# DLRM tower kernel: six one-hot tables instead of seven, a trimmed Gram block, the last layer's dot product moved to the Vector engine, and a reordered start-up

A Trainium2 kernel in raw Bass, reviewed for correctness before it was run.

## The reference

~~~python
import numpy as np
import jax
import jax.numpy as jnp
def _softmax(x, axis=-1):
    return jax.nn.softmax(x, axis=axis)
def _gelu(x):
    return jax.nn.gelu(x, approximate=True)
def _silu(x):
    return jax.nn.silu(x)
def _sigmoid(x):
    return jax.nn.sigmoid(x)
def _layernorm(x, axis=-1, eps=1e-05):
    m = jnp.mean(x, axis=axis, keepdims=True)
    v = jnp.var(x, axis=axis, keepdims=True)
    return (x - m) / jnp.sqrt(v + eps)
def _scatter_add(tgt, idx, src, axis=0):
    return tgt.at[idx].add(src)
def _segment_sum(src, seg, n):
    return jax.ops.segment_sum(src, seg, n)
kernel_name = 'mk_dlrm_tower_d1_rec_r8_521570'
def setup_inputs(seed: int=0):
    np.random.seed(seed)
    _w = jnp.asarray
    def _rec_inputs():
        import jax
        import jax.numpy as jnp
        _tk = jax.random.key(seed)
        ids = jnp.stack([jax.random.randint(jax.random.fold_in(_tk, 200 + f), (2048,), 0, v, jnp.int32) for f, v in enumerate([125000, 1250, 12500, 1000, 1250, 12500, 12500, 12500, 1000, 1250, 1000, 12500, 1000, 1250, 1000, 1000, 1250, 12500, 1250, 12500, 1250, 1000, 12500, 1250, 1250, 1250])], axis=1)
        tbl_0 = 0.05 * jax.random.normal(jax.random.fold_in(_tk, 500 + 0), (125000, 128), jnp.float32)
        tbl_1 = 0.05 * jax.random.normal(jax.random.fold_in(_tk, 500 + 1), (1250, 128), jnp.float32)
        tbl_2 = 0.05 * jax.random.normal(jax.random.fold_in(_tk, 500 + 2), (12500, 128), jnp.float32)
        tbl_3 = 0.05 * jax.random.normal(jax.random.fold_in(_tk, 500 + 3), (1000, 128), jnp.float32)
        tbl_4 = 0.05 * jax.random.normal(jax.random.fold_in(_tk, 500 + 4), (1250, 128), jnp.float32)
        tbl_5 = 0.05 * jax.random.normal(jax.random.fold_in(_tk, 500 + 5), (12500, 128), jnp.float32)
        tbl_6 = 0.05 * jax.random.normal(jax.random.fold_in(_tk, 500 + 6), (12500, 128), jnp.float32)
        tbl_7 = 0.05 * jax.random.normal(jax.random.fold_in(_tk, 500 + 7), (12500, 128), jnp.float32)
        tbl_8 = 0.05 * jax.random.normal(jax.random.fold_in(_tk, 500 + 8), (1000, 128), jnp.float32)
        tbl_9 = 0.05 * jax.random.normal(jax.random.fold_in(_tk, 500 + 9), (1250, 128), jnp.float32)
        tbl_10 = 0.05 * jax.random.normal(jax.random.fold_in(_tk, 500 + 10), (1000, 128), jnp.float32)
        tbl_11 = 0.05 * jax.random.normal(jax.random.fold_in(_tk, 500 + 11), (12500, 128), jnp.float32)
        tbl_12 = 0.05 * jax.random.normal(jax.random.fold_in(_tk, 500 + 12), (1000, 128), jnp.float32)
        tbl_13 = 0.05 * jax.random.normal(jax.random.fold_in(_tk, 500 + 13), (1250, 128), jnp.float32)
        tbl_14 = 0.05 * jax.random.normal(jax.random.fold_in(_tk, 500 + 14), (1000, 128), jnp.float32)
        tbl_15 = 0.05 * jax.random.normal(jax.random.fold_in(_tk, 500 + 15), (1000, 128), jnp.float32)
        tbl_16 = 0.05 * jax.random.normal(jax.random.fold_in(_tk, 500 + 16), (1250, 128), jnp.float32)
        tbl_17 = 0.05 * jax.random.normal(jax.random.fold_in(_tk, 500 + 17), (12500, 128), jnp.float32)
        tbl_18 = 0.05 * jax.random.normal(jax.random.fold_in(_tk, 500 + 18), (1250, 128), jnp.float32)
        tbl_19 = 0.05 * jax.random.normal(jax.random.fold_in(_tk, 500 + 19), (12500, 128), jnp.float32)
        tbl_20 = 0.05 * jax.random.normal(jax.random.fold_in(_tk, 500 + 20), (1250, 128), jnp.float32)
        tbl_21 = 0.05 * jax.random.normal(jax.random.fold_in(_tk, 500 + 21), (1000, 128), jnp.float32)
        tbl_22 = 0.05 * jax.random.normal(jax.random.fold_in(_tk, 500 + 22), (12500, 128), jnp.float32)
        tbl_23 = 0.05 * jax.random.normal(jax.random.fold_in(_tk, 500 + 23), (1250, 128), jnp.float32)
        tbl_24 = 0.05 * jax.random.normal(jax.random.fold_in(_tk, 500 + 24), (1250, 128), jnp.float32)
        tbl_25 = 0.05 * jax.random.normal(jax.random.fold_in(_tk, 500 + 25), (1250, 128), jnp.float32)
        _rk = jax.random.fold_in(_tk, 7)
        r_dense_proj = -0.000520686 + 1.00062 * jax.random.normal(jax.random.fold_in(_rk, 101), (2048, 128), jnp.float32)
        W_top1 = 0.0405887 * jax.random.normal(jax.random.fold_in(_tk, 801), (607, 512), jnp.float32)
        W_top2 = 0.0441942 * jax.random.normal(jax.random.fold_in(_tk, 802), (512, 256), jnp.float32)
        W_top3 = 0.0625 * jax.random.normal(jax.random.fold_in(_tk, 803), (256, 1), jnp.float32)
        b_top1 = jnp.zeros((512,), jnp.float32)
        b_top2 = jnp.zeros((256,), jnp.float32)
        return (r_dense_proj, ids, tbl_0, tbl_1, tbl_2, tbl_3, tbl_4, tbl_5, tbl_6, tbl_7, tbl_8, tbl_9, tbl_10, tbl_11, tbl_12, tbl_13, tbl_14, tbl_15, tbl_16, tbl_17, tbl_18, tbl_19, tbl_20, tbl_21, tbl_22, tbl_23, tbl_24, tbl_25, W_top1, b_top1, W_top2, b_top2, W_top3)
    r_dense_proj, ids, tbl_0, tbl_1, tbl_2, tbl_3, tbl_4, tbl_5, tbl_6, tbl_7, tbl_8, tbl_9, tbl_10, tbl_11, tbl_12, tbl_13, tbl_14, tbl_15, tbl_16, tbl_17, tbl_18, tbl_19, tbl_20, tbl_21, tbl_22, tbl_23, tbl_24, tbl_25, W_top1, b_top1, W_top2, b_top2, W_top3 = _rec_inputs()
    def _L0_rec_setup():
        import jax, jax.numpy as jnp
        import numpy as np
        key = jax.random.key(seed)
        k1, k2 = jax.random.split(key)
        B, N_SPARSE, D = (2048, 26, 128)
        dense_proj = jax.random.normal(k1, (B, D), dtype=jnp.float32)
        sparse_embs = jax.random.normal(k2, (B, N_SPARSE, D), dtype=jnp.float32)
        return {'dense_proj': dense_proj, 'sparse_embs': sparse_embs}
    _L0_rec_all = _L0_rec_setup()
    _L0_rec_in = {k: v for k, v in _L0_rec_all.items() if k in ()}
    del _L0_rec_all
    return {'r_dense_proj': r_dense_proj, 'ids': ids, 'tbl_0': tbl_0, 'tbl_1': tbl_1, 'tbl_2': tbl_2, 'tbl_3': tbl_3, 'tbl_4': tbl_4, 'tbl_5': tbl_5, 'tbl_6': tbl_6, 'tbl_7': tbl_7, 'tbl_8': tbl_8, 'tbl_9': tbl_9, 'tbl_10': tbl_10, 'tbl_11': tbl_11, 'tbl_12': tbl_12, 'tbl_13': tbl_13, 'tbl_14': tbl_14, 'tbl_15': tbl_15, 'tbl_16': tbl_16, 'tbl_17': tbl_17, 'tbl_18': tbl_18, 'tbl_19': tbl_19, 'tbl_20': tbl_20, 'tbl_21': tbl_21, 'tbl_22': tbl_22, 'tbl_23': tbl_23, 'tbl_24': tbl_24, 'tbl_25': tbl_25, 'W_top1': W_top1, 'b_top1': b_top1, 'W_top2': W_top2, 'b_top2': b_top2, 'W_top3': W_top3}
def reference(r_dense_proj, ids, tbl_0, tbl_1, tbl_2, tbl_3, tbl_4, tbl_5, tbl_6, tbl_7, tbl_8, tbl_9, tbl_10, tbl_11, tbl_12, tbl_13, tbl_14, tbl_15, tbl_16, tbl_17, tbl_18, tbl_19, tbl_20, tbl_21, tbl_22, tbl_23, tbl_24, tbl_25, W_top1, b_top1, W_top2, b_top2, W_top3):
    import jax
    import jax.numpy as jnp
    def _L0_rec_ref(dense_proj, sparse_embs):
        import jax, jax.numpy as jnp
        import numpy as np
        all_vecs = jnp.concatenate([dense_proj[:, None, :], sparse_embs], axis=1)
        n = all_vecs.shape[1]
        interactions = jnp.einsum('bnd,bmd->bnm', all_vecs, all_vecs)
        rows, cols = np.triu_indices(n, k=1)
        interact_flat = interactions[:, rows, cols]
        return jnp.concatenate([dense_proj, interact_flat], axis=1)
    e = jnp.stack([tbl_0[ids[:, 0]], tbl_1[ids[:, 1]], tbl_2[ids[:, 2]], tbl_3[ids[:, 3]], tbl_4[ids[:, 4]], tbl_5[ids[:, 5]], tbl_6[ids[:, 6]], tbl_7[ids[:, 7]], tbl_8[ids[:, 8]], tbl_9[ids[:, 9]], tbl_10[ids[:, 10]], tbl_11[ids[:, 11]], tbl_12[ids[:, 12]], tbl_13[ids[:, 13]], tbl_14[ids[:, 14]], tbl_15[ids[:, 15]], tbl_16[ids[:, 16]], tbl_17[ids[:, 17]], tbl_18[ids[:, 18]], tbl_19[ids[:, 19]], tbl_20[ids[:, 20]], tbl_21[ids[:, 21]], tbl_22[ids[:, 22]], tbl_23[ids[:, 23]], tbl_24[ids[:, 24]], tbl_25[ids[:, 25]]], axis=1)
    z = _L0_rec_ref(r_dense_proj, e)
    z = z.reshape(z.shape[0], -1)
    h = jnp.concatenate([z, r_dense_proj], axis=1)
    h = jnp.maximum(h @ W_top1 + b_top1, 0.0)
    h = jnp.maximum(h @ W_top2 + b_top2, 0.0)
    y = h @ W_top3
    return y
_drawn_inputs = setup_inputs
def setup_inputs(seed=0):
    import zlib
    import numpy as np
    out = dict(_drawn_inputs(seed))
    spreads = {'b_top1': (0.0, 0.1), 'b_top2': (0.0, 0.1)}
    factors = {}
    for name, (base, spread) in spreads.items():
        noise = np.random.default_rng([zlib.crc32(name.encode()), seed]).standard_normal(out[name].shape)
        drawn = base * np.exp(spread * noise) if base else spread * noise
        out[name] = jnp.asarray(drawn.astype(out[name].dtype))
    for name, factor in factors.items():
        out[name] = (out[name] * factor).astype(out[name].dtype)
    return out
~~~

## The kernel before

This version passed the check below.

~~~python
from contextlib import ExitStack
import concourse.bass as bass
from concourse import mybir
F32 = mybir.dt.float32
F32R = mybir.dt.float32r
I32 = mybir.dt.int32
ACT = mybir.ActivationFunctionType
ALU = mybir.AluOpType
P = 128
BATCH, D = 2048, 128
NT = 26
NV = NT + 1
HOT = (3, 8, 10, 12, 14, 15, 21)
COLD = tuple(t for t in range(NT) if t not in HOT)
ROWS_HOT = 1000
KT = 8
KP = ROWS_HOT // KT
NH, NC = len(HOT), len(COLD)
CHUNK, TILES, PAIR = 512, 4, 256
CHUNKS = BATCH // CHUNK
GB = 4
STEP_TABLES = [range(q, min(q + GB, NC)) for q in range(0, NC, GB)]
TB = len(STEP_TABLES)
J = 4
GROUPS = CHUNK // J
GT = GROUPS // TILES
GG = 4
STEPS = GT // GG
NPAIR = NV * (NV - 1) // 2
ZK = 3
ZP = NPAIR // ZK
H1, H2 = 512, 256
M1, M2 = H1 // P, H2 // P
TRI = [range(m, min(m + 4, NV)) for m in range(1, NV, 4)]
NTRI = len(TRI)
TRI_EVEN, TRI_ODD = (NTRI + 1) // 2, NTRI // 2
NS = 32
HALF = KT // 2
HALVES = 2 * NH
SLOTS = (0,) + tuple(1 + t for t in HOT) + tuple(1 + t for t in COLD)
def pair_rows():
    rows = []
    for m in range(1, NV):
        for n in range(m):
            a, b = sorted((SLOTS[n], SLOTS[m]))
            rows.append(D + a * NV - a * (a + 1) // 2 + b - a - 1)
    return rows
def hot_half(s):
    return 7 * (s // 8) + s % 8 if s % 8 < 7 else None
MLP_ITEMS = [("z", 0), ("z", 1), ("z", 2), ("h1", 0), ("h1", 1), ("h1", 2), ("h1", 3),
             ("h2", 0), ("h2", 1), ("y", 0)]
SPREAD = (1, 2, 3, 5, 7, 9, 11, 13, 14, 15)
def mlp_plan(last):
    plan = {s: [] for s in range(TILES * STEPS)}
    if not last:
        for u in range(2):
            for s, item in zip(SPREAD, MLP_ITEMS):
                plan[2 * STEPS * u + s].append((u, *item))
    else:
        for u in range(2):
            for s, item in zip((0, 1, 1, 2, 3, 4, 5, 6, 7, 8), MLP_ITEMS):
                plan[STEPS * u + s].append((u, *item))
        plan[2 * STEPS].append(("triangle", None, None))
        for s, item in zip((2, 3, 4, 5, 7, 9, 11, 13, 14, 15), MLP_ITEMS):
            plan[2 * STEPS + s].append(("half 0", *item))
    return plan
NOTHING = {s: [] for s in range(TILES * STEPS)}
def unit_of(c, unit):
    if unit in (0, 1):
        return 2 * (c - 1) + unit, slice(2 * unit, 2 * unit + 2), slice(0, GROUPS), c
    h = int(unit[-1])
    return 2 * (CHUNKS - 1) + h, slice(0, J), slice(h * GROUPS // 2, (h + 1) * GROUPS // 2), CHUNKS + h
def dlrm_kernel(nc, idx, ids_rows, dense_t, hot_tables, cold_tables, w1_pairs, w1_dense, b1, w2, b2, w3, out):
    ctx = ExitStack()
    with ctx:
        def sb(name, shape, dt=F32):
            return ctx.enter_context(nc.sbuf_tensor(name, shape, dt))
        def sem(name):
            return ctx.enter_context(nc.semaphore(name))
        ident = sb("ident", [P, P])
        row_no_i = sb("row_no_i", [P, KT], I32)
        row_no = sb("row_no", [P, KT])
        idx_sb = sb("idx_sb", [P, TILES, NC], I32)
        ids_b = sb("ids_b", [P, 2, PAIR], I32)
        tab_hi = sb("tab_hi", [P, NH, KT, D], F32R)
        tab_lo = sb("tab_lo", [P, NH, KT, D], F32R)
        onehot = sb("onehot", [P, 2, HALF, PAIR], F32R)
        rows = sb("rows", [P, 2, NC, D])
        X = sb("X", [P, TILES, P * NS])
        G = sb("G", [P, NV - 1, GROUPS])
        Zt = sb("Zt", [P, J, NPAIR])
        dense_x = sb("dense_x", [P, CHUNK])
        dense_m = sb("dense_m", [P, CHUNK])
        z_hi = sb("z_hi", [P, ZK + 1, PAIR], F32R)
        z_lo = sb("z_lo", [P, ZK + 1, PAIR], F32R)
        w1_hi = sb("w1_hi", [P, ZK + 1, H1], F32R)
        w1_lo = sb("w1_lo", [P, ZK + 1, H1], F32R)
        w2_sb = sb("w2_sb", [P, M1, H2])
        w3_sb = sb("w3_sb", [P, M2])
        b1_sb = sb("b1_sb", [P, M1])
        b2_sb = sb("b2_sb", [P, M2])
        h1 = sb("h1", [P, M1, PAIR])
        h2 = sb("h2", [P, M2, PAIR])
        y_sb = sb("y_sb", [1, PAIR])
        def hot_raw(q):
            return X[:, 2 + q // 4, (q % 4) * KT * D:(q % 4 + 1) * KT * D]
        g_flat = G[:, :, :].rearrange("p m g -> p (m g)")
        w1_raw = g_flat[:, 0:(ZK + 2) * H1].rearrange("p (k n) -> p k n", k=ZK + 2)
        ps_ids = ctx.enter_context(nc.psum_tensor("ps_ids", [P, 2, PAIR], F32))
        ps_hot = ctx.enter_context(nc.psum_tensor("ps_hot", [P, 512], F32))
        ps_xt = ctx.enter_context(nc.psum_tensor("ps_xt", [P, 2, GB * P], F32))
        ps_g = ctx.enter_context(nc.psum_tensor("ps_g", [P, 2, 512], F32))
        ps_m = ctx.enter_context(nc.psum_tensor("ps_m", [P, 2, 512], F32))
        def dense_of(unit, js, gs):
            src = dense_m if unit in (0, 1) else dense_x
            return src[:, :].rearrange("p (j g) -> p j g", j=J)[:, js, gs]
        def by_member(z, js):
            return z[:, ZK, :].rearrange("p (j g) -> p j g", j=js.stop - js.start)
        def pack_triangle(copy, i, gn):
            for o, m in enumerate(TRI[i]):
                off = m * (m - 1) // 2
                last = copy(Zt[0:gn, :, off:off + m],
                            ps_m[0:gn, i % 2, o * P:(o + 1) * P].rearrange("p (j n) -> p j n", j=J)[:, :, 0:m])
            return last
        idx_loaded = [sem(f"idx_loaded_{t}") for t in range(TILES)]
        gathered = [[sem(f"gathered_{r}_{b}") for b in range(TB)] for r in range(2)]
        ids_loaded = [sem(f"ids_loaded_{h}") for h in range(2)]
        ids_used = sem("ids_used")
        hot_loaded = [sem(f"hot_loaded_{q}") for q in range(NH)]
        slots_free = sem("slots_free")
        w1_loaded = sem("w1_loaded")
        small_loaded = sem("small_loaded")
        dense_x_loaded = sem("dense_x_loaded")
        dense_m_loaded = sem("dense_m_loaded")
        ident_zero = sem("ident_zero")
        ident_ready = sem("ident_ready")
        pad_ready = sem("pad_ready")
        iota_ready = sem("iota_ready")
        row_no_ready = sem("row_no_ready")
        hot_hi_ready = sem("hot_hi_ready")
        hot_ready = sem("hot_ready")
        wd_ready = sem("wd_ready")
        w_hi_ready = sem("w_hi_ready")
        w_ready = sem("w_ready")
        onehot_ready = sem("onehot_ready")
        onehot_used = sem("onehot_used")
        hot_in_x = sem("hot_in_x")
        dense_in_x = sem("dense_in_x")
        xt_done = sem("xt_done")
        xt_in_x = sem("xt_in_x")
        gram_done = sem("gram_done")
        gram_in_g = sem("gram_in_g")
        tri_done = sem("tri_done")
        zt_even = sem("zt_even")
        zt_odd = sem("zt_odd")
        z_done = sem("z_done")
        z_hi_ready = sem("z_hi_ready")
        z_ready = sem("z_ready")
        zd_ready = sem("zd_ready")
        h1_done = sem("h1_done")
        h1_ready = sem("h1_ready")
        h2_done = sem("h2_done")
        h2_ready = sem("h2_ready")
        y_done = sem("y_done")
        y_ready = sem("y_ready")
        y_free = sem("y_free")
        stored = sem("stored")
        block = ctx.enter_context(nc.Block())
        @block.sync
        def _(sp):
            def load_ids(c, m):
                pair, q = 2 * c + m // NH, m % NH
                if isinstance(c, int) and 2 * NH * c + m < 2:
                    pass
                else:
                    sp.wait_ge(ids_used, 2 * NH * c + m - 1)
                sp.dma_start(ids_b[0:KP, m % 2:m % 2 + 1, :],
                             ids_rows[bass.ds(pair, 1), q:q + 1, :].broadcast_to([KP, 1, PAIR])
                             ).then_inc(ids_loaded[m % 2], 16)
            def store(c, unit):
                U, js, gs, _ = unit_of(c, unit)
                sp.wait_ge(y_ready, U + 1)
                chunk_no = c - 1 if unit in (0, 1) else CHUNKS - 1
                rows_out = out[bass.ds(chunk_no * CHUNK, CHUNK), :].rearrange("(j g) o -> o j g", j=J)
                sp.dma_start(rows_out[:, js, gs],
                             y_sb[0:1, :].rearrange("o (j g) -> o j g", j=js.stop - js.start)).then_inc(stored, 16)
                sp.wait_ge(stored, 16 * (U + 1))
                sp.sem_inc(y_free, 1)
            def load_idx(k, t):
                sp.dma_start(idx_sb[:, t, :], idx[:, bass.ds(k, 1), :].rearrange("p o q -> p (o q)")
                             ).then_inc(idx_loaded[t], 16)
            def load_dense_x(c):
                sp.dma_start(dense_x[:, :], dense_t[:, bass.ds(c * CHUNK, CHUNK)]).then_inc(dense_x_loaded, 16)
            for t in range(TILES):
                load_idx(t, t)
            for q in range(NH):
                sp.dma_start(hot_raw(q)[0:KP, :], hot_tables[q].rearrange("(p k) d -> p (k d)", k=KT)
                             ).then_inc(hot_loaded[q], 16)
                if q < 2:
                    load_ids(0, q)
            load_dense_x(0)
            sp.sem_inc(y_free, 1)
            for m in range(2, 5):
                load_ids(0, m)
            sp.dma_start(w1_raw[0:ZP, 0:ZK, :], w1_pairs.rearrange("(k p) n -> p k n", p=ZP)).then_inc(w1_loaded, 16)
            sp.dma_start(w1_raw[:, ZK:ZK + 2, :], w1_dense.rearrange("(k p) n -> p k n", p=P)).then_inc(w1_loaded, 16)
            load_ids(0, 5)
            sp.dma_start(w2_sb[:, :, :], w2.rearrange("(k p) n -> p k n", p=P)).then_inc(small_loaded, 16)
            load_ids(0, 6)
            sp.dma_start(w3_sb[:, :], w3.rearrange("(k p) o -> p (k o)", p=P), allow_slow_non_contiguous=True).then_inc(small_loaded, 16)
            sp.dma_start(b1_sb[:, :], b1.rearrange("(k p) -> p k", p=P), allow_slow_non_contiguous=True).then_inc(small_loaded, 16)
            sp.dma_start(b2_sb[:, :], b2.rearrange("(k p) -> p k", p=P), allow_slow_non_contiguous=True).then_inc(small_loaded, 16)
            for m in range(NH, NH + 2):
                load_ids(0, m)
            def next_idx(c, t):
                sp.wait_ge(xt_done, TB * (TILES * c + t + 1))
                load_idx(TILES * (c + 1) + t, t)
            def chunk(c, first, last):
                for i in range(2 * NH if not last else NH - 2):
                    load_ids(c, NH + 2 + i)
                    if not last:
                        if i == 1:
                            next_idx(c, 0)
                        if i == 3:
                            sp.wait_ge(dense_in_x, 4 * c + 4)
                            load_dense_x(c + 1)
                        if i == 5:
                            next_idx(c, 1)
                        if i == 8 and not first:
                            store(c, 0)
                        if i == 9:
                            next_idx(c, 2)
                        if i == 10:
                            if not first:
                                sp.wait_ge(zd_ready, 2 * c)
                            sp.dma_start(dense_m[:, :], dense_t[:, bass.ds(c * CHUNK, CHUNK)]).then_inc(dense_m_loaded, 16)
                        if i == 12:
                            next_idx(c, 3)
                if not first:
                    if last:
                        store(c, 0)
                    store(c, 1)
            chunk(0, True, False)
            with sp.Fori(1, CHUNKS - 1) as c:
                chunk(c, False, False)
            chunk(CHUNKS - 1, False, True)
            store(CHUNKS, "half 0")
            store(CHUNKS, "half 1")
        @block.gpsimd
        def _(pool):
            pool.iota(row_no_i[:, :], pattern=[[1, KT]], base=0, channel_multiplier=KT).then_inc(iota_ready, 1)
            def gather_tile(c, t, first):
                k = TILES * c + t
                r = t % 2
                for q in range(NC):
                    if q % GB == 0 and not (first and t < 2):
                        pool.wait_ge(xt_done, TB * (k - 2) + q // GB + 1)
                    if q == 0:
                        pool.wait_ge(idx_loaded[t], 16 * (c + 1))
                    if q % GB == 0 and not first:
                        pool.sem_inc(slots_free, 1)
                    pool.indirect_dma_start(rows[:, r, q, :], None, cold_tables[q],
                                            bass.IndirectOffsetOnAxis(ap=idx_sb[:, t, q:q + 1], axis=0)
                                            ).then_inc(gathered[r][q // GB], 16)
            def chunk(c, first, last):
                for t in range(TILES):
                    if first and t == 0:
                        gather_tile(c, t, first)
                        pool.memset(ident[:, :], 0.0).then_inc(ident_zero, 1)
                        pool.wait_ge(ident_zero, 1)
                        pool.affine_select(out=ident[:, :], in_=ident[:, :], compare_op=ALU.not_equal, fill=1.0,
                                           base=0, pattern=[[-1, P]], channel_multiplier=1).then_inc(ident_ready, 1)
                    else:
                        gather_tile(c, t, first)
            chunk(0, True, False)
            with pool.Fori(1, CHUNKS - 1) as c:
                chunk(c, False, False)
            chunk(CHUNKS - 1, False, True)
        @block.tensor
        def _(pe):
            def hot_step(pair, half):
                q, part = half // 2, half % 2
                n = NH * pair + q
                pe.wait_ge(onehot_ready, HALVES * pair + half + 1)
                if part == 0:
                    pe.wait_ge(hot_in_x, n)
                for k in range(HALF):
                    for w in (tab_hi, tab_lo):
                        last = nc.tensor.matmul(ps_hot[:, 0:PAIR], w[0:KP, q, part * HALF + k, :],
                                                onehot[0:KP, part, k, :],
                                                start=(part == 0 and k == 0 and w is tab_hi),
                                                stop=(part == 1 and k == HALF - 1 and w is tab_lo))
                last.then_inc(onehot_used, 1)
            def turn_step(c, t, b, first_use):
                bank = (TB * t + b) % 2
                done = TB * (TILES * c + t) + b
                pe.wait_ge(gathered[t % 2][b], 16 * len(STEP_TABLES[b]) * (2 * c + t // 2 + 1))
                if not first_use:
                    pe.wait_ge(xt_in_x, done - 1)
                for i, q in enumerate(STEP_TABLES[b]):
                    last = nc.tensor.transpose(ps_xt[:, bank, i * P:(i + 1) * P], rows[:, t % 2, q, :], ident[:, :])
                last.then_inc(xt_done, 1)
            def gram_step(c, t, b, first_use):
                k = TILES * c + t
                bank = b % 2
                if b == 0:
                    pe.wait_ge(hot_in_x, NH * (2 * c + t // 2 + 1))
                    pe.wait_ge(dense_in_x, 2 * (2 * c + t // 2 + 1))
                    pe.wait_ge(xt_in_x, TB * (k + 1))
                if not first_use:
                    pe.wait_ge(gram_in_g, STEPS * k + b - 1)
                for i in range(GG):
                    at = (GG * b + i) * J * NS
                    four = X[:, t, at:at + J * NS]
                    last = nc.tensor.matmul(ps_g[:, bank, i * J * NV:(i + 1) * J * NV], four,
                                            four.rearrange("p (j n) -> p j n", n=NS)[:, :, 0:NV], start=True, stop=True)
                last.then_inc(gram_done, 1)
            def triangle(units, runs, gs, grams):
                pe.wait_ge(gram_in_g, grams)
                for i, ms in enumerate(TRI):
                    if i >= 2:
                        pe.wait_ge((zt_even, zt_odd)[i % 2], (TRI_EVEN, TRI_ODD)[i % 2] * runs + i // 2)
                    elif units is not None:
                        pe.wait_ge((h2_ready, y_ready)[i], (M2, 1)[i] * units)
                    for o, m in enumerate(ms):
                        last = nc.tensor.transpose(ps_m[0:gs.stop - gs.start, i % 2, o * P:(o + 1) * P], G[:, m - 1, gs],
                                                   ident[:, :])
                    last.then_inc(tri_done, 1)
            def three_passes(acc, w_hi, w_lo, x_hi, x_lo, rows_k, start, stop):
                nc.tensor.matmul(acc, w_hi(rows_k), x_hi(rows_k), start=start, stop=False)
                nc.tensor.matmul(acc, w_hi(rows_k), x_lo(rows_k), start=False, stop=False)
                return nc.tensor.matmul(acc, w_lo(rows_k), x_hi(rows_k), start=False, stop=stop)
            def mlp_item(c, unit, what, i):
                U, js, gs, runs = unit_of(c, unit)
                bank = MLP_ITEMS.index((what, i)) % 2
                gn = gs.stop - gs.start
                if what == "z":
                    pe.wait_ge(zt_even, TRI_EVEN * runs)
                    pe.wait_ge(zt_odd, TRI_ODD * runs)
                    if i == 0 and unit == 1:
                        pe.wait_ge(h2_ready, M2 * U)
                    elif i == 1 and unit == 1:
                        pe.wait_ge(y_ready, U)
                    elif i == 2:
                        pe.wait_ge(z_ready, ZK * U + 1)
                    for jj, j in enumerate(range(js.start, js.stop)):
                        last = nc.tensor.transpose(ps_m[0:ZP, bank, jj * gn:(jj + 1) * gn],
                                                   Zt[0:gn, j, i * ZP:(i + 1) * ZP], ident[0:gn, 0:gn])
                    last.then_inc(z_done, 1)
                elif what == "h1":
                    pe.wait_ge(z_ready, ZK * U + ZK)
                    pe.wait_ge(zd_ready, U + 1)
                    if i >= 2:
                        pe.wait_ge(h1_ready, M1 * U + i - 1)
                    cols = slice(i * P, (i + 1) * P)
                    for k in (ZK, 0, 1, 2):
                        kp = P if k == ZK else ZP
                        last = three_passes(ps_m[:, bank, 0:PAIR],
                                            lambda r: w1_hi[0:r, k, cols], lambda r: w1_lo[0:r, k, cols],
                                            lambda r: z_hi[0:r, k, :], lambda r: z_lo[0:r, k, :],
                                            kp, k == ZK, k == ZK - 1)
                    last.then_inc(h1_done, 1)
                elif what == "h2":
                    pe.wait_ge(h1_ready, M1 * U + M1)
                    cols = slice(i * P, (i + 1) * P)
                    for k in range(M1):
                        last = nc.tensor.matmul(ps_m[:, bank, 0:PAIR], w2_sb[:, k, cols], h1[:, k, :],
                                                start=(k == 0), stop=(k == M1 - 1))
                    last.then_inc(h2_done, 1)
                else:
                    pe.wait_ge(h2_ready, M2 * U + M2)
                    for k in range(M2):
                        last = nc.tensor.matmul(ps_m[0:1, bank, 0:PAIR], w3_sb[:, k:k + 1], h2[:, k, :],
                                                start=(k == 0), stop=(k == M2 - 1))
                    last.then_inc(y_done, 1)
            def chunk(c, first, last):
                plan = mlp_plan(last) if not first else NOTHING
                for t in range(TILES):
                    for b in range(STEPS):
                        s = STEPS * (t % 2) + b
                        gram_step(c, t, b, first and t == 0 and b < 2)
                        turn = b - (STEPS - TB)
                        if turn >= 0 and not (last and t == TILES - 1):
                            if t == TILES - 1:
                                turn_step(c + 1, 0, turn, False)
                            else:
                                turn_step(c, t + 1, turn, False)
                        if hot_half(s) is not None and not (last and t >= 2):
                            hot_step(2 * c + 1 + t // 2, hot_half(s))
                        for unit, what, i in plan[STEPS * t + b]:
                            if unit == "triangle":
                                triangle(2 * c, c, slice(0, GROUPS // 2), STEPS * TILES * c + STEPS * TILES // 2)
                            else:
                                mlp_item(c, unit, what, i)
                if last:
                    triangle(2 * c + 1, c + 1, slice(GROUPS // 2, GROUPS), STEPS * TILES * (c + 1))
                else:
                    triangle(None if first else 2 * c, c, slice(0, GROUPS), STEPS * TILES * (c + 1))
            for half in range(HALVES):
                if half % 2 == 0:
                    pe.wait_ge(hot_ready, half // 2 + 1)
                hot_step(0, half)
            pe.wait_ge(ident_ready, 1)
            for b in range(TB):
                turn_step(0, 0, b, b < 2)
            pe.wait_ge(pad_ready, 1)
            chunk(0, True, False)
            pe.wait_ge(w_ready, 1)
            pe.wait_ge(small_loaded, 64)
            with pe.Fori(1, CHUNKS - 1) as c:
                chunk(c, False, False)
            chunk(CHUNKS - 1, False, True)
            for what, i in MLP_ITEMS:
                mlp_item(CHUNKS, "half 1", what, i)
        @block.scalar
        def _(act):
            def pair_in_x(c, h):
                return X[:, 2 * h:2 * h + 2, :].rearrange("p t (s n) -> p t s n", n=NS)
            def hot_evac(c, h, pair, q):
                act.wait_ge(onehot_used, HALVES * pair + 2 * q + 2)
                if q == 0:
                    act.wait_ge(dense_x_loaded, 16 * (c + 1))
                    for t in range(2):
                        nc.scalar.copy(
                            pair_in_x(c, h)[:, t, :, 0].rearrange("p (g j) -> p g j", j=J),
                            dense_x[:, :].rearrange("p (j g) -> p g j", j=J)[:, GT * (2 * h + t):GT * (2 * h + t + 1), :])\
                          .then_inc(dense_in_x, 1)
                nc.scalar.copy(pair_in_x(c, h)[:, :, :, 1 + q],
                               ps_hot[:, 0:PAIR].rearrange("p (t s) -> p t s", t=2)).then_inc(hot_in_x, 1)
            def turn_evac(c, t, b):
                act.wait_ge(xt_done, TB * (TILES * c + t) + b + 1)
                n0, nq = 1 + NH + GB * b, len(STEP_TABLES[b])
                nc.scalar.copy(X[:, t, :].rearrange("p (s n) -> p s n", n=NS)[:, :, n0:n0 + nq],
                               ps_xt[:, (TB * t + b) % 2, 0:nq * P].rearrange("p (n s) -> p s n", n=nq)
                               ).then_inc(xt_in_x, 1)
            def gram_evac(c, t, b):
                k = TILES * c + t
                act.wait_ge(gram_done, STEPS * k + b + 1)
                g0 = GT * t + GG * b
                for j in range(J):
                    q = slice(32 * j, 32 * j + 32)
                    last = nc.scalar.copy(
                        G[q, :, g0:g0 + GG],
                        ps_g[q, b % 2, 0:GG * J * NV].rearrange("p (i m) -> p m i", i=GG)[:, NV * j + 1:NV * (j + 1), :])
                last.then_inc(gram_in_g, 1)
            def triangle(runs, gn):
                for i in range(1, NTRI, 2):
                    act.wait_ge(tri_done, NTRI * runs + i + 1)
                    pack_triangle(nc.scalar.copy, i, gn).then_inc(zt_odd, 1)
            def mlp_item(c, unit, what, i):
                U, js, gs, _ = unit_of(c, unit)
                bank = MLP_ITEMS.index((what, i)) % 2
                if what == "z":
                    act.wait_ge(z_done, ZK * U + i + 1)
                    if i == 0:
                        if unit in (0, 1):
                            act.wait_ge(dense_m_loaded, 16 * c)
                        nc.scalar.copy(by_member(z_hi, js), dense_of(unit, js, gs)).then_inc(z_hi_ready, 1)
                    nc.scalar.copy(z_hi[0:ZP, i, :], ps_m[0:ZP, bank, 0:PAIR]).then_inc(z_hi_ready, 1)
                elif what == "h1":
                    act.wait_ge(h1_done, M1 * U + i + 1)
                    nc.scalar.activation(h1[:, i, :], ps_m[:, bank, 0:PAIR], ACT.Relu, bias=b1_sb[:, i:i + 1]
                                         ).then_inc(h1_ready, 1)
                elif what == "h2":
                    act.wait_ge(h2_done, M2 * U + i + 1)
                    nc.scalar.activation(h2[:, i, :], ps_m[:, bank, 0:PAIR], ACT.Relu, bias=b2_sb[:, i:i + 1]
                                         ).then_inc(h2_ready, 1)
            def chunk(c, first, last):
                plan = mlp_plan(last) if not first else NOTHING
                if not first:
                    act.wait_ge(tri_done, NTRI * c)
                for t in range(TILES):
                    for b in range(STEPS):
                        s = STEPS * (t % 2) + b
                        gram_evac(c, t, b)
                        turn = b - (STEPS - TB)
                        if turn >= 0 and not (last and t == TILES - 1):
                            if t == TILES - 1:
                                turn_evac(c + 1, 0, turn)
                            else:
                                turn_evac(c, t + 1, turn)
                        half = hot_half(s)
                        if half is not None and half % 2 == 1 and not (last and t >= 2):
                            if t >= 2:
                                hot_evac(c + 1, 0, 2 * c + 2, half // 2)
                            else:
                                hot_evac(c, 1, 2 * c + 1, half // 2)
                        for unit, what, i in plan[STEPS * t + b]:
                            if unit == "triangle":
                                triangle(c, GROUPS // 2)
                            else:
                                mlp_item(c, unit, what, i)
                triangle(c + 1 if last else c, GROUPS // 2 if last else GROUPS)
            for q in range(NH):
                act.wait_ge(hot_loaded[q], 16)
                nc.scalar.copy(tab_hi[0:KP, q, :, :].rearrange("p k d -> p (k d)"), hot_raw(q)[0:KP, :]
                               ).then_inc(hot_hi_ready, 1)
            for q in range(NH):
                hot_evac(0, 0, 0, q)
            act.wait_ge(w1_loaded, 32)
            nc.scalar.copy(w1_hi[0:ZP, 0:ZK, :], w1_raw[0:ZP, 0:ZK, :]).then_inc(w_hi_ready, 1)
            act.wait_ge(wd_ready, 1)
            nc.scalar.copy(w1_hi[:, ZK, :], w1_raw[:, ZK, :]).then_inc(w_hi_ready, 1)
            act.wait_ge(small_loaded, 64)
            for b in range(TB):
                turn_evac(0, 0, b)
            act.wait_ge(w_ready, 1)
            chunk(0, True, False)
            with act.Fori(1, CHUNKS - 1) as c:
                chunk(c, False, False)
            chunk(CHUNKS - 1, False, True)
            for what, i in MLP_ITEMS:
                mlp_item(CHUNKS, "half 1", what, i)
        @block.vector
        def _(dve):
            def make_onehot(c, odd, half):
                pair = 2 * c + odd
                q, part = half // 2, half % 2
                done = HALVES * pair + half
                slot = (NH * odd + q) % 2
                if part == 0:
                    dve.wait_ge(ids_loaded[slot], 16 * (NH * c + (NH * odd + q) // 2 + 1))
                    nc.vector.tensor_copy(ps_ids[0:KP, slot, :], ids_b[0:KP, slot, :]).then_inc(ids_used, 1)
                    dve.wait_ge(ids_used, NH * pair + q + 1)
                if not (isinstance(pair, int) and done < 2):
                    dve.wait_ge(onehot_used, done - 1)
                for k in range(HALF):
                    kk = part * HALF + k
                    last = nc.vector.tensor_scalar(onehot[0:KP, part, k, :], ps_ids[0:KP, slot, :],
                                                   row_no[0:KP, kk:kk + 1], None, ALU.is_equal)
                last.then_inc(onehot_ready, 1)
            def triangle(runs, gn):
                for i in range(0, NTRI, 2):
                    dve.wait_ge(tri_done, NTRI * runs + i + 1)
                    pack_triangle(nc.vector.tensor_copy, i, gn).then_inc(zt_even, 1)
            def mlp_item(c, unit, what, i):
                U, js, gs, _ = unit_of(c, unit)
                bank = MLP_ITEMS.index((what, i)) % 2
                if what == "z":
                    if i == 0:
                        dve.wait_ge(z_hi_ready, (ZK + 1) * U + 1)
                        nc.vector.tensor_tensor(by_member(z_lo, js), dense_of(unit, js, gs), by_member(z_hi, js),
                                                ALU.subtract).then_inc(zd_ready, 1)
                    dve.wait_ge(z_hi_ready, (ZK + 1) * U + 2 + i)
                    nc.vector.tensor_tensor(z_lo[0:ZP, i, :], ps_m[0:ZP, bank, 0:PAIR], z_hi[0:ZP, i, :],
                                            ALU.subtract).then_inc(z_ready, 1)
                elif what == "y":
                    dve.wait_ge(y_done, U + 1)
                    dve.wait_ge(y_free, U + 1)
                    nc.vector.tensor_copy(y_sb[0:1, :], ps_m[0:1, bank, 0:PAIR]
                                          ).then_inc(y_ready, 1)
            def chunk(c, first, last):
                plan = mlp_plan(last) if not first else NOTHING
                for t in range(TILES):
                    for b in range(STEPS):
                        s = STEPS * (t % 2) + b
                        half = hot_half(s)
                        if half is not None and not (last and t >= 2):
                            nxt = (c, 1) if t < 2 else (c + 1, 0)
                            if half + 1 < HALVES:
                                make_onehot(*nxt, half + 1)
                            elif not (last and t >= 1):
                                make_onehot(c + 1, t // 2, 0)
                        for unit, what, i in plan[STEPS * t + b]:
                            if unit == "triangle":
                                triangle(c, GROUPS // 2)
                            else:
                                mlp_item(c, unit, what, i)
                triangle(c + 1 if last else c, GROUPS // 2 if last else GROUPS)
            dve.wait_ge(iota_ready, 1)
            nc.vector.tensor_copy(row_no[:, :], row_no_i[:, :]).then_inc(row_no_ready, 1)
            dve.wait_ge(row_no_ready, 1)
            for q in range(NH):
                if q < 2:
                    make_onehot(0, 0, q)
                dve.wait_ge(hot_hi_ready, q + 1)
                nc.vector.tensor_tensor(tab_lo[0:KP, q, :, :].rearrange("p k d -> p (k d)"), hot_raw(q)[0:KP, :],
                                        tab_hi[0:KP, q, :, :].rearrange("p k d -> p (k d)"),
                                        ALU.subtract).then_inc(hot_ready, 1)
            for half in range(2, HALVES):
                make_onehot(0, 0, half)
            dve.wait_ge(hot_ready, NH)
            nc.vector.memset(X[:, :, :].rearrange("p t (s n) -> p t s n", n=NS)[:, :, :, NV:NS], 0.0).then_inc(pad_ready, 1)
            dve.wait_ge(w1_loaded, 32)
            nc.vector.tensor_tensor(w1_raw[:, ZK, :], w1_raw[:, ZK, :], w1_raw[:, ZK + 1, :], ALU.add).then_inc(wd_ready, 1)
            dve.wait_ge(w_hi_ready, 1)
            nc.vector.tensor_tensor(w1_lo[0:ZP, 0:ZK, :], w1_raw[0:ZP, 0:ZK, :], w1_hi[0:ZP, 0:ZK, :], ALU.subtract)
            dve.wait_ge(w_hi_ready, 2)
            dve.wait_ge(wd_ready, 1)
            nc.vector.tensor_tensor(w1_lo[:, ZK, :], w1_raw[:, ZK, :], w1_hi[:, ZK, :], ALU.subtract).then_inc(w_ready, 1)
            make_onehot(0, 1, 0)
            chunk(0, True, False)
            with dve.Fori(1, CHUNKS - 1) as c:
                chunk(c, False, False)
            chunk(CHUNKS - 1, False, True)
            for what, i in MLP_ITEMS:
                mlp_item(CHUNKS, "half 1", what, i)
def kernel(**inputs):
    import numpy as np
    import concourse.bacc as bacc
    from concourse.bass_utils import run_bass_kernel_spmd
    a = {n: np.asarray(v) for n, v in inputs.items()}
    ids = a["ids"].reshape(CHUNKS, J, TILES, GT, NT)
    idx = np.ascontiguousarray(ids[..., list(COLD)].transpose(3, 1, 0, 2, 4)).reshape(P, CHUNKS * TILES, NC)
    ids_rows = np.ascontiguousarray(ids[..., list(HOT)].transpose(0, 4, 2, 3, 1)).reshape(CHUNKS, NH, 2, PAIR)
    ids_rows = np.ascontiguousarray(ids_rows.transpose(0, 2, 1, 3)).reshape(2 * CHUNKS, NH, PAIR)
    w1 = a["W_top1"]
    arrays = {
        "idx": idx,
        "ids_rows": ids_rows,
        "dense_t": np.ascontiguousarray(a["r_dense_proj"].T),
        "w1_pairs": np.ascontiguousarray(w1[np.array(pair_rows())]),
        "w1_dense": np.ascontiguousarray(np.concatenate([w1[0:D], w1[D + NPAIR:]])),
        "b1": a["b_top1"], "w2": a["W_top2"], "b2": a["b_top2"], "w3": a["W_top3"],
    }
    for t in HOT + COLD:
        arrays[f"tbl_{t}"] = a[f"tbl_{t}"]
    nc = bacc.Bacc("TRN2", target_bir_lowering=False, num_devices=1)
    ap = {n: nc.dram_tensor(n, v.shape, mybir.dt.from_np(v.dtype), kind="ExternalInput").ap()
          for n, v in arrays.items()}
    out = nc.dram_tensor("out", (BATCH, 1), F32, kind="ExternalOutput").ap()
    dlrm_kernel(nc, ap["idx"], ap["ids_rows"], ap["dense_t"], [ap[f"tbl_{t}"] for t in HOT],
                [ap[f"tbl_{t}"] for t in COLD], ap["w1_pairs"], ap["w1_dense"], ap["b1"], ap["w2"], ap["b2"],
                ap["w3"], out)
    r = run_bass_kernel_spmd(nc, [arrays], core_ids=[0])
    return r.results[0]["out"]
~~~

## The change

The change moves table 21 from the one-hot matmul path to the gathered path, leaving six hot tables and twenty cold ones, so that each tile has five full transpose steps. It trims the Gram product and its transposes to the 123 useful rows. It replaces the two final w3 matmuls by a Vector-engine weighted sum followed by one ones-matmul. At start-up it loads the hot tables from the ACT queue, brings the first index and id rows forward, and interleaves one-hot building with the table splitting.

~~~diff
--- before.py
+++ after.py
@@ -9,9 +9,9 @@
 P = 128
 BATCH, D = 2048, 128
 NT = 26
 NV = NT + 1
-HOT = (3, 8, 10, 12, 14, 15, 21)
+HOT = (3, 8, 10, 12, 14, 15)
 COLD = tuple(t for t in range(NT) if t not in HOT)
 ROWS_HOT = 1000
 KT = 8
 KP = ROWS_HOT // KT
@@ -26,8 +26,9 @@
 GT = GROUPS // TILES
 GG = 4
 STEPS = GT // GG
 NPAIR = NV * (NV - 1) // 2
+GM = (J - 1) * 32 + NV
 ZK = 3
 ZP = NPAIR // ZK
 H1, H2 = 512, 256
 M1, M2 = H1 // P, H2 // P
@@ -44,10 +45,11 @@
         for n in range(m):
             a, b = sorted((SLOTS[n], SLOTS[m]))
             rows.append(D + a * NV - a * (a + 1) // 2 + b - a - 1)
     return rows
+HOT_AT = tuple(s for s in range(2 * STEPS) if s % 4 < 3)
 def hot_half(s):
-    return 7 * (s // 8) + s % 8 if s % 8 < 7 else None
+    return HOT_AT.index(s) if s in HOT_AT else None
 MLP_ITEMS = [("z", 0), ("z", 1), ("z", 2), ("h1", 0), ("h1", 1), ("h1", 2), ("h1", 3),
              ("h2", 0), ("h2", 1), ("y", 0)]
 SPREAD = (1, 2, 3, 5, 7, 9, 11, 13, 14, 15)
 def mlp_plan(last):
@@ -100,8 +102,10 @@
         b1_sb = sb("b1_sb", [P, M1])
         b2_sb = sb("b2_sb", [P, M2])
         h1 = sb("h1", [P, M1, PAIR])
         h2 = sb("h2", [P, M2, PAIR])
+        hw = sb("hw", [P, PAIR])
+        ones = sb("ones", [P, 1])
         y_sb = sb("y_sb", [1, PAIR])
         def hot_raw(q):
             return X[:, 2 + q // 4, (q % 4) * KT * D:(q % 4 + 1) * KT * D]
         g_flat = G[:, :, :].rearrange("p m g -> p (m g)")
@@ -160,8 +164,11 @@
         h1_done = sem("h1_done")
         h1_ready = sem("h1_ready")
         h2_done = sem("h2_done")
         h2_ready = sem("h2_ready")
+        ones_ready = sem("ones_ready")
+        hw_first = sem("hw_first")
+        hw_ready = sem("hw_ready")
         y_done = sem("y_done")
         y_ready = sem("y_ready")
         y_free = sem("y_free")
         stored = sem("stored")
@@ -190,15 +197,13 @@
                 sp.dma_start(idx_sb[:, t, :], idx[:, bass.ds(k, 1), :].rearrange("p o q -> p (o q)")
                              ).then_inc(idx_loaded[t], 16)
             def load_dense_x(c):
                 sp.dma_start(dense_x[:, :], dense_t[:, bass.ds(c * CHUNK, CHUNK)]).then_inc(dense_x_loaded, 16)
-            for t in range(TILES):
+            load_idx(0, 0)
+            for m in range(2):
+                load_ids(0, m)
+            for t in range(1, TILES):
                 load_idx(t, t)
-            for q in range(NH):
-                sp.dma_start(hot_raw(q)[0:KP, :], hot_tables[q].rearrange("(p k) d -> p (k d)", k=KT)
-                             ).then_inc(hot_loaded[q], 16)
-                if q < 2:
-                    load_ids(0, q)
             load_dense_x(0)
             sp.sem_inc(y_free, 1)
             for m in range(2, 5):
                 load_ids(0, m)
@@ -311,9 +316,9 @@
                     pe.wait_ge(gram_in_g, STEPS * k + b - 1)
                 for i in range(GG):
                     at = (GG * b + i) * J * NS
                     four = X[:, t, at:at + J * NS]
-                    last = nc.tensor.matmul(ps_g[:, bank, i * J * NV:(i + 1) * J * NV], four,
+                    last = nc.tensor.matmul(ps_g[0:GM, bank, i * J * NV:(i + 1) * J * NV], four[:, 0:GM],
                                             four.rearrange("p (j n) -> p j n", n=NS)[:, :, 0:NV], start=True, stop=True)
                 last.then_inc(gram_done, 1)
             def triangle(units, runs, gs, grams):
                 pe.wait_ge(gram_in_g, grams)
@@ -322,10 +327,10 @@
                         pe.wait_ge((zt_even, zt_odd)[i % 2], (TRI_EVEN, TRI_ODD)[i % 2] * runs + i // 2)
                     elif units is not None:
                         pe.wait_ge((h2_ready, y_ready)[i], (M2, 1)[i] * units)
                     for o, m in enumerate(ms):
-                        last = nc.tensor.transpose(ps_m[0:gs.stop - gs.start, i % 2, o * P:(o + 1) * P], G[:, m - 1, gs],
-                                                   ident[:, :])
+                        last = nc.tensor.transpose(ps_m[0:gs.stop - gs.start, i % 2, o * P:o * P + GM],
+                                                   G[0:GM, m - 1, gs], ident[0:GM, 0:GM])
                     last.then_inc(tri_done, 1)
             def three_passes(acc, w_hi, w_lo, x_hi, x_lo, rows_k, start, stop):
                 nc.tensor.matmul(acc, w_hi(rows_k), x_hi(rows_k), start=start, stop=False)
                 nc.tensor.matmul(acc, w_hi(rows_k), x_lo(rows_k), start=False, stop=False)
@@ -367,13 +372,11 @@
                         last = nc.tensor.matmul(ps_m[:, bank, 0:PAIR], w2_sb[:, k, cols], h1[:, k, :],
                                                 start=(k == 0), stop=(k == M1 - 1))
                     last.then_inc(h2_done, 1)
                 else:
-                    pe.wait_ge(h2_ready, M2 * U + M2)
-                    for k in range(M2):
-                        last = nc.tensor.matmul(ps_m[0:1, bank, 0:PAIR], w3_sb[:, k:k + 1], h2[:, k, :],
-                                                start=(k == 0), stop=(k == M2 - 1))
-                    last.then_inc(y_done, 1)
+                    pe.wait_ge(hw_ready, U + 1)
+                    nc.tensor.matmul(ps_m[0:1, bank, 0:PAIR], ones[:, :], hw[:, :],
+                                     start=True, stop=True).then_inc(y_done, 1)
             def chunk(c, first, last):
                 plan = mlp_plan(last) if not first else NOTHING
                 for t in range(TILES):
                     for b in range(STEPS):
@@ -406,8 +409,9 @@
             pe.wait_ge(pad_ready, 1)
             chunk(0, True, False)
             pe.wait_ge(w_ready, 1)
             pe.wait_ge(small_loaded, 64)
+            pe.wait_ge(ones_ready, 1)
             with pe.Fori(1, CHUNKS - 1) as c:
                 chunk(c, False, False)
             chunk(CHUNKS - 1, False, True)
             for what, i in MLP_ITEMS:
@@ -437,9 +441,9 @@
                 k = TILES * c + t
                 act.wait_ge(gram_done, STEPS * k + b + 1)
                 g0 = GT * t + GG * b
                 for j in range(J):
-                    q = slice(32 * j, 32 * j + 32)
+                    q = slice(32 * j, min(32 * j + 32, GM))
                     last = nc.scalar.copy(
                         G[q, :, g0:g0 + GG],
                         ps_g[q, b % 2, 0:GG * J * NV].rearrange("p (i m) -> p m i", i=GG)[:, NV * j + 1:NV * (j + 1), :])
                 last.then_inc(gram_in_g, 1)
@@ -491,8 +495,11 @@
                             else:
                                 mlp_item(c, unit, what, i)
                 triangle(c + 1 if last else c, GROUPS // 2 if last else GROUPS)
             for q in range(NH):
+                act.dma_start(hot_raw(q)[0:KP, :], hot_tables[q].rearrange("(p k) d -> p (k d)", k=KT)
+                              ).then_inc(hot_loaded[q], 16)
+            for q in range(NH):
                 act.wait_ge(hot_loaded[q], 16)
                 nc.scalar.copy(tab_hi[0:KP, q, :, :].rearrange("p k d -> p (k d)"), hot_raw(q)[0:KP, :]
                                ).then_inc(hot_hi_ready, 1)
             for q in range(NH):
@@ -543,8 +550,17 @@
                                                 ALU.subtract).then_inc(zd_ready, 1)
                     dve.wait_ge(z_hi_ready, (ZK + 1) * U + 2 + i)
                     nc.vector.tensor_tensor(z_lo[0:ZP, i, :], ps_m[0:ZP, bank, 0:PAIR], z_hi[0:ZP, i, :],
                                             ALU.subtract).then_inc(z_ready, 1)
+                elif what == "h2":
+                    dve.wait_ge(h2_ready, M2 * U + i + 1)
+                    if i == 0:
+                        nc.vector.tensor_scalar(hw[:, :], h2[:, 0, :], w3_sb[:, 0:1], None, ALU.mult
+                                                ).then_inc(hw_first, 1)
+                    else:
+                        dve.wait_ge(hw_first, U + 1)
+                        nc.vector.scalar_tensor_tensor(hw[:, :], h2[:, i, :], w3_sb[:, i:i + 1], hw[:, :],
+                                                       ALU.mult, ALU.add).then_inc(hw_ready, 1)
                 elif what == "y":
                     dve.wait_ge(y_done, U + 1)
                     dve.wait_ge(y_free, U + 1)
                     nc.vector.tensor_copy(y_sb[0:1, :], ps_m[0:1, bank, 0:PAIR]
@@ -566,20 +582,19 @@
                                 triangle(c, GROUPS // 2)
                             else:
                                 mlp_item(c, unit, what, i)
                 triangle(c + 1 if last else c, GROUPS // 2 if last else GROUPS)
+            nc.vector.memset(ones[:, :], 1.0).then_inc(ones_ready, 1)
             dve.wait_ge(iota_ready, 1)
             nc.vector.tensor_copy(row_no[:, :], row_no_i[:, :]).then_inc(row_no_ready, 1)
             dve.wait_ge(row_no_ready, 1)
             for q in range(NH):
-                if q < 2:
-                    make_onehot(0, 0, q)
+                make_onehot(0, 0, 2 * q)
+                make_onehot(0, 0, 2 * q + 1)
                 dve.wait_ge(hot_hi_ready, q + 1)
                 nc.vector.tensor_tensor(tab_lo[0:KP, q, :, :].rearrange("p k d -> p (k d)"), hot_raw(q)[0:KP, :],
                                         tab_hi[0:KP, q, :, :].rearrange("p k d -> p (k d)"),
                                         ALU.subtract).then_inc(hot_ready, 1)
-            for half in range(2, HALVES):
-                make_onehot(0, 0, half)
             dve.wait_ge(hot_ready, NH)
             nc.vector.memset(X[:, :, :].rearrange("p t (s n) -> p t s n", n=NS)[:, :, :, NV:NS], 0.0).then_inc(pad_ready, 1)
             dve.wait_ge(w1_loaded, 32)
             nc.vector.tensor_tensor(w1_raw[:, ZK, :], w1_raw[:, ZK, :], w1_raw[:, ZK + 1, :], ALU.add).then_inc(wd_ready, 1)
@@ -589,8 +604,9 @@
             dve.wait_ge(wd_ready, 1)
             nc.vector.tensor_tensor(w1_lo[:, ZK, :], w1_raw[:, ZK, :], w1_hi[:, ZK, :], ALU.subtract).then_inc(w_ready, 1)
             make_onehot(0, 1, 0)
             chunk(0, True, False)
+            dve.wait_ge(small_loaded, 64)
             with dve.Fori(1, CHUNKS - 1) as c:
                 chunk(c, False, False)
             chunk(CHUNKS - 1, False, True)
             for what, i in MLP_ITEMS:
~~~

## The check

The check is the build for the chip, then a run in the instruction-level simulator with its race detector on. The run must end, and the outputs must be finite and agree with the reference within bounds. The ways it can end:

A. it passes
B. a data race: two accesses to the same memory (SBUF, PSUM or DRAM) that nothing orders, a PSUM bank conflict among them
C. a semaphore race: a wait that different increments can meet, or an increment or clear that is not ordered with a wait and can change what the wait sees
D. deadlock or hang: instructions wait on each other for ever, whether the build finds the cycle, the simulator stops, or the run times out
E. NaN or inf turns up in an output or on the way
F. wrong values: finite, but they differ from the reference by more than the check allows
G. a read of memory that was never written or still holds another tile's data, or an access out of bounds
H. the build refuses the kernel: no space, an operand or instruction that the hardware rules do not allow, or a check of the builder such as low-precision accumulation
I. the chip stops the program with an error

## The review, before the run

**Derived sizes.** `NH`=6, `NC`=20, `TB`=5 (all steps of 4), `HALVES`=12, `GM`=123. `HOT_AT` has 12 entries, which matches `HALVES`. Code that derives from these names follows. Literals tuned for `NH`=7 need checking one by one.

**Id loads at start-up: least trusted place.**
- SP runs m=0,1, then 2..4, then `load_ids(0, 5)`, then `load_ids(0, 6)`, then `for m in range(NH, NH + 2)`.
- With `NH`=7 that loop gave 7, 8. With `NH`=6 it gives 6, 7, so m=6 is loaded twice.
- Both calls wait only for `ids_used >= 5`. Both write `ids_b[0:KP, 0:1, :]` and add 16 to `ids_loaded[0]`. SP never waits on `ids_loaded`, so nothing orders the two writes.
- The Trainium skill's DMA page ("DMA: Bandwidth & Descriptors") says DMAs on one queue are not ordered without a completion wait. This is a write-write race.
- The DVE wait for m=6 is `16 * (0 + 3 + 1)` = 64. The count is 48 before m=6, so either copy, or a mix of both, can meet it. The second copy is then unordered with the DVE's `tensor_copy` out of that slot.
- `ids_loaded[0]` stays 16 too high from then on. The m=8 wait for 80 is already met before m=8 is loaded.
- Only w3, b1 and b2 are issued between the two copies. The DVE still has one-hots, table splits, the pad memset and the w1 work to do before its wait for 64, so the overlapping write comes first.

**Index reload.** `chunk` loops `i in range(2 * NH)`, now 0..11, but `if i == 12: next_idx(c, 3)` is unchanged and never runs. `idx_loaded[3]` stays at 16, while Pool's gather for c=1, t=3 waits for `16 * (c + 1)` = 32. This hangs, but only in the second chunk, well after the start-up race.

**Other SP literals.** i=1, 3, 5, 8, 9 and 10 all still occur. Their waits point to work the other engines reach without SP. Steady loads m=8..19 tile correctly, and the last chunk does 8..11.

**One-hot preamble.** Half h waits for `onehot_used >= h-1`. PE half 2q waits for `hot_ready` q+1, set at the end of the previous DVE trip of concern. ACT's `tab_hi` copies do not depend on the DVE. No cycle.

**Final layer.**
- `hw`: the DVE rewrites it after its own earlier "y" item waited on `y_done`. The in-place second step waits on `hw_first`.
- `h2`: ACT rewrites it after `h2_done` of the next unit. PE issues that matmul after a "y" that waited on `hw_ready`, so the DVE reads are finished.
- `w3_sb` is covered by `dve.wait_ge(small_loaded, 64)`, and `ones` by `ones_ready`.
- `ps_m` bank 1 is free for "y", because `hw_ready` implies both `h2` evacuations.

**Gram trim.** Rows 27..31 of the first three quadrants come from the zeroed pad. The last quadrant copies 96..122. `pack_triangle` reads at most column 96+25 of each block, below 123. No unwritten read.

**ACT-queue table loads.** `hot_raw` lies in X tiles 2 and 3. The `tab_hi` and `tab_lo` reads precede the pad memset and the later evacuations through `hot_ready` and `onehot_used`. Safe.

**Build and numerics.** SBUF use falls by several KiB net, and the semaphores still fit. The y sum stays fp32.

Two faults are certain from the code: the double load and the missing reload. The double load happens first and breaks memory order before any wait can hang. A detector that assumes queue order would still find the second copy unordered with the DVE's `tensor_copy`. One that judges the shared count would call it a semaphore race.

Chances: A 1, B 54, C 18, D 23, E 0, F 2, G 1, H 1, I 0.

Forecast: B

## The result

The version failed with a data race.

~~~text
RaceCondition: Single-core race (core 0)
WRITE(ids_b) without proper synchronization with prior op WRITE(ids_b) that updates ids_loaded_0 to 64, but this WRITE only waited on ids_loaded_0 >= 48. Both are SDMA packets (numbered per (queue, engine) ring, over the whole run, in the order their producers registered them): prior is packets on HWDGE queue of SP (qSPDynamicHW) engines 0,1,2,3,4 (#14 on engine 0); current is packets on HWDGE queue of SP (qSPDynamicHW) engines 0,1,2,3,4 (#18 on engine 0): same ring (engine 0), but no packet from #14 up to (not including) #18 carries DMB or WB, and a bit on the later packet itself orders nothi [cut]
Prior Instruction I-72 :  SP DMACopy wait:S[ids_used]>=5 out=[dt.int32@ids_b_set:[[512, 125], [1, 256]]] in=[dt.int32@ids_rows_set+1536:[[0, 125], [1, 256]]] queue=qSPDynamicHW mode=Copy oob_is_err=True cce_op=AluOpType.bypass single_packet=False ant_dge_precooked=True  update:S[ids_loaded_0]+=16
Current Instruction I-77 :  SP DMACopy wait:S[ids_used]>=5 out=[dt.int32@ids_b_set:[[512, 125], [1, 256]]] in=[dt.int32@ids_rows_set+1536:[[0, 125], [1, 256]]] queue=qSPDynamicHW mode=Copy oob_is_err=True cce_op=AluOpType.bypass single_packet=False ant_dge_precooked=True  update:S[ids_loaded_0]+=16
~~~

## The repair

A later version passed the same check. Against the failing version:

~~~diff
--- before.py
+++ after.py
@@ -205,17 +205,17 @@
                 load_idx(t, t)
             load_dense_x(0)
             sp.sem_inc(y_free, 1)
-            for m in range(2, 5):
+            for m in range(2, 4):
                 load_ids(0, m)
             sp.dma_start(w1_raw[0:ZP, 0:ZK, :], w1_pairs.rearrange("(k p) n -> p k n", p=ZP)).then_inc(w1_loaded, 16)
             sp.dma_start(w1_raw[:, ZK:ZK + 2, :], w1_dense.rearrange("(k p) n -> p k n", p=P)).then_inc(w1_loaded, 16)
+            load_ids(0, 4)
+            sp.dma_start(w2_sb[:, :, :], w2.rearrange("(k p) n -> p k n", p=P)).then_inc(small_loaded, 16)
             load_ids(0, 5)
-            sp.dma_start(w2_sb[:, :, :], w2.rearrange("(k p) n -> p k n", p=P)).then_inc(small_loaded, 16)
-            load_ids(0, 6)
             sp.dma_start(w3_sb[:, :], w3.rearrange("(k p) o -> p (k o)", p=P), allow_slow_non_contiguous=True).then_inc(small_loaded, 16)
             sp.dma_start(b1_sb[:, :], b1.rearrange("(k p) -> p k", p=P), allow_slow_non_contiguous=True).then_inc(small_loaded, 16)
             sp.dma_start(b2_sb[:, :], b2.rearrange("(k p) -> p k", p=P), allow_slow_non_contiguous=True).then_inc(small_loaded, 16)
-            for m in range(NH, NH + 2):
+            for m in range(6, NH + 2):
                 load_ids(0, m)
             def next_idx(c, t):
                 sp.wait_ge(xt_done, TB * (TILES * c + t + 1))
@@ -229,17 +229,17 @@
                         if i == 3:
                             sp.wait_ge(dense_in_x, 4 * c + 4)
                             load_dense_x(c + 1)
-                        if i == 5:
+                        if i == 4:
                             next_idx(c, 1)
-                        if i == 8 and not first:
+                        if i == 7 and not first:
                             store(c, 0)
+                        if i == 8:
+                            next_idx(c, 2)
                         if i == 9:
-                            next_idx(c, 2)
-                        if i == 10:
                             if not first:
                                 sp.wait_ge(zd_ready, 2 * c)
                             sp.dma_start(dense_m[:, :], dense_t[:, bass.ds(c * CHUNK, CHUNK)]).then_inc(dense_m_loaded, 16)
-                        if i == 12:
+                        if i == 10:
                             next_idx(c, 3)
                 if not first:
                     if last:
~~~

## Which parts matter

Each of these was run through the same check:

- the repair without its part at lines 218 to 218 (from `for m in range(NH, NH + 2):`) of the failing version: passed the check
- the repair without its part at lines 232 to 238 (from `if i == 5:`) of the failing version: passed the check
- only the part of the repair at lines 208 to 208 (from `for m in range(2, 5):`) of the failing version: deadlocked ("DeadlockException: Deadlock detected! / simulate(): machine quiescent with 10 timeline(s) still parked — deadlock: /   core 0 I-1313: parked on SemWait { wait: SyncWait { sync_type: semaphore, id: 134, ant_name: Some("hot_ready"), wait_mode: sem_ge_imm, wait_value: Some(5), wait_reg: None }, receive_overhead_ns: 12 }")
- the repair without its part at lines 212 to 214 (from `load_ids(0, 5)`) of the failing version: deadlocked ("DeadlockException: Deadlock detected! / simulate(): machine quiescent with 10 timeline(s) still parked — deadlock: /   core 0 I-1325: parked on SemWait { wait: SyncWait { sync_type: semaphore, id: 134, ant_name: Some("hot_ready"), wait_mode: sem_ge_imm, wait_value: Some(5), wait_reg: None }, receive_overhead_ns: 12 }")
- the repair without its part at lines 242 to 242 (from `if i == 12:`) of the failing version: deadlocked ("DeadlockException: Deadlock detected! / simulate(): machine quiescent with 7 timeline(s) still parked — deadlock: /   core 0 I-2504: parked on SemWait { wait: SyncWait { sync_type: semaphore, id: 109, ant_name: Some("gathered_1_0"), wait_mode: sem_ge_reg, wait_value: None, wait_reg: Some("PE_tmp_2277") }, receive_overhead_ns: 12 }")
- only the part of the repair at lines 212 to 214 (from `load_ids(0, 5)`) of the failing version: failed with a data race, as before

## Why

The table set shrank from seven hot tables to six, but the start-up id loads mix literals with `NH`. SP runs m=0,1, then `for m in range(2, 5):`, then `load_ids(0, 5)`, `load_ids(0, 6)`, and last `for m in range(NH, NH + 2):`. With `NH`=7 the last loop gave 7 and 8. With `NH`=6 it gives 6 and 7, so m=6 is loaded twice.

The tool's numbers fit this exactly:
- For m=6, `pair, q = 2 * c + m // NH, m % NH` gives pair 1, q 0. That is element offset 6*256 = 1536, the `ids_rows_set+1536` of both instructions. The slot is m % 2 = 0, hence `ids_loaded_0`.
- Slot 0 is loaded by m=0, 2, 4 and 6, so the first copy of m=6 raises the count to 64.
- Both copies wait only for `ids_used` >= m-1 = 5. The fifth increment of `ids_used` follows the DVE's wait for m=4, which is 16*(4//2+1) = 48. That is the tool's "only waited on ids_loaded_0 >= 48".
- Between the two copies SP issues the w3, b1 and b2 loads and waits for none of them. The tool adds that the shared ring orders nothing, since no packet in between carries a barrier.

In the repair, lines 208 and 212-214 together remove the race. The loop becomes `range(2, 4)`, m=4 and m=5 move to later places, and the explicit `load_ids(0, 6)` goes. Each of m=2..7 is then loaded once. This cures the fault, because the second write no longer exists.

The two parts work only as a pair:
- Line 208 alone, and the repair without lines 212-214, both deadlock. Here m=4 is never loaded. SP comes to the first `load_ids(0, 6)` after m=5 and parks on `ids_used` >= 5. The DVE, in trip q=4 of its preamble, parks on `ids_loaded[0]` >= 48 with the count at 32. The fifth `ids_used` increment would come right after that DVE wait, and the m=4 load that was meant to release the DVE is not in SP's code; the next slot-0 load, m=6, is the one SP is parked before. `hot_ready` stays at 4 and PE parks on 5, as printed.
- Lines 212-214 alone load m=4 twice, in `range(2, 5)` and again after w1. That run failed with a data race.

Line 242 mends a second, independent fault. `chunk` loops i over 0..11, so `if i == 12:` never reached `next_idx(c, 3)`. The repair without that line deadlocks at `gathered_1_0`. `idx_loaded[3]` stays at 16 while Pool's gather for c=1, t=3 waits for 32. PE's wait there is 16*4*(2+1+1) = 256, and only 192 can arrive. The race hid this.

Line 218 changes nothing, since `range(6, NH + 2)` and `range(NH, NH + 2)` are equal at `NH`=6. Lines 232-238 only move work earlier. Without either part the repair still passed.

A smaller repair would drop only `load_ids(0, 6)` and make the `i == 12` branch reachable, leaving m=4 and m=5 in place. It is not run. The runs also do not show what the doubled count would have done to values.

## On a chip

Both copies carry the same bytes, so by the code the overlapping writes alone change no value. The Trainium skill's DMA page ("DMA: Bandwidth & Descriptors") has two copies in flight on one semaphore filling each other's count. `ids_loaded[0]` also stays 16 ahead, so by the code the DVE could take m=8's ids before they land; no chip run is shown, and the missing index reload would hang this version in the second chunk anyway.

## The review in hindsight

The forecast was right and the mechanism was named exactly. The deciding step was substituting the new `NH` into SP's literal sequence: "With `NH`=7 that loop gave 7, 8. With `NH`=6 it gives 6, 7, so m=6 is loaded twice." It then checked that SP never waits on `ids_loaded`, and gave the same slot, count and wait that the tool printed.

It also found the unreachable `if i == 12: next_idx(c, 3)` and placed it after the race. The repair without line 242 confirms that as a separate deadlock.

One flaw is real but harmless. It says `hot_ready` q+1 is "set at the end of the previous DVE trip of concern". In the code it is set at the end of DVE trip q itself, after both halves of q are made. The conclusion still holds: half 2q+1 needs `onehot_used` >= 2q, so PE halves up to 2q-1, and those need `hot_ready` no higher than q.

## What to carry to other kernels

When a constant that sizes a loop changes, write out every hand-unrolled sequence that mixes literals with that constant, and check that each index is issued exactly once. A repeated index here was a race, and a missing one was a deadlock. Check also that every `if i == literal` inside a loop is still within the new trip count. One queue does not order two DMAs into the same bytes, even when they carry the same data: something before the second must show its issuer that the first is complete, as SP's waits on `ids_used` do in this kernel, behind the DVE's waits on `ids_loaded`.
